# A change to a kernel

A Trainium2 kernel in Tile for eight cores. Each change is traced through the code before it is run; then its result is given, and at the end why.

## The inputs

From the reference program:

~~~python
kernel_name = 'mk_xattn_ffn_d1_seqx_r4_ec5ece'
~~~

The reference program's inputs, by name, type and shape, before any split over the cores:

~~~text
x: bfloat16 [8, 512, 256]
ctx_1024: bfloat16 [8, 1601, 256]
L0_xattn_Wq: bfloat16 [256, 256]
L0_xattn_bq: bfloat16 [256]
L0_xattn_Wk: bfloat16 [256, 256]
L0_xattn_bk: bfloat16 [256]
L0_xattn_Wv: bfloat16 [256, 256]
L0_xattn_bv: bfloat16 [256]
L0_xattn_Wo: bfloat16 [256, 256]
L0_xattn_bo: bfloat16 [256]
L0_ffn_w_gate: bfloat16 [704, 256]
L0_ffn_w_up: bfloat16 [704, 256]
L0_ffn_w_down: bfloat16 [256, 704]
~~~

## The kernel

This version passes the check below.

~~~python
from contextlib import ExitStack
import concourse.bass as bass
from concourse import mybir
from concourse.masks import make_identity
F32 = mybir.dt.float32
BF = mybir.dt.bfloat16
I32 = mybir.dt.int32
ALU = mybir.AluOpType
ACTF = mybir.ActivationFunctionType
AX = mybir.AxisListType
ALL = ("core_a", "core_b", "hbm")
B, S, D, SK, H, HD, FI = 8, 512, 256, 1601, 16, 16, 704
NT = 13
HORD = (0, 2, 4, 6, 1, 3, 5, 7)
GROUPS = [list(range(8))]
BIG = float(2**22)
SHRINK = 1.0 + 2.0**-20
def input_shard_spec():
    return {
        "x": (ALL, None, None),
        "ctx_1024": (ALL, None, None),
        "L0_ffn_w_gate": (ALL, None),
        "L0_ffn_w_up": (ALL, None),
        "L0_ffn_w_down": (ALL, None),
    }
def kernel(tc, ins, outs):
    nc = tc.nc
    ET = mybir.EngineType
    with tc.sbuf_pool(name="const", bufs=1) as cp, tc.sbuf_pool(
        name="work", bufs=3
    ) as wp, tc.sbuf_pool(name="pt", bufs=5) as ptp, tc.psum_pool(
        name="psM", bufs=1
    ) as psM, tc.tile_pool(
        name="dr", bufs=1, space=bass.MemoryType.DRAM
    ) as dp:
        with tc.manual_schedule(engines={ET.PE, ET.Activation, ET.DVE, ET.Pool}):
            _kernel(tc, nc, ins, outs, cp, wp, ptp, psM, dp)
def _kernel(tc, nc, ins, outs, cp, wp, ptp, psM, dp):
    x_d, ctx_d, out_d = ins["x"], ins["ctx_1024"], outs[0]
    V, A, G, T = nc.vector, nc.scalar, nc.gpsimd, nc.tensor
    xs = cp.tile([128, 4, D], BF, name="xs")
    xsrc = x_d[0].rearrange("(t p) d -> p t d", p=128)
    wnat = {k: cp.tile([128, 2, D], BF, name="n" + k) for k in ("Wq", "Wk", "Wv", "Wo")}
    cx = cp.tile([128, 12, D], BF, name="cx")
    cxl = cp.tile([65, D], BF, name="cxl")
    csrc = ctx_d[0, 0:1536].rearrange("(p t) d -> p t d", t=12)
    bcol = cp.tile([128, 4, 2], BF, name="bcol")
    bo_b = cp.tile([128, D], BF, name="bo_b")
    wsh = cp.tile([128, 3, 11, 16], BF, name="wsh")
    def wload(eng, k):
        eng.dma_start(out=wnat[k][:], in_=ins["L0_xattn_" + k][:, :].rearrange("(b p) d -> p b d", p=128))
    def bload(i, k):
        nc.sync.dma_start(
            out=bcol[:, i], in_=ins["L0_xattn_" + k][:].rearrange("(b p) -> p b", p=128), allow_slow_non_contiguous=True
        )
    nc.sync.dma_start(out=xs[:, 0:2], in_=xsrc[:, 0:2])
    wload(A, "Wq")
    nc.sync.dma_start(out=cx[:, 0:4], in_=csrc[:, 0:4])
    wload(A, "Wk")
    bload(0, "bq")
    bload(1, "bk")
    wload(nc.sync, "Wv")
    nc.sync.dma_start(out=cx[:, 4:8], in_=csrc[:, 4:8])
    nc.sync.dma_start(out=cx[:, 8:12], in_=csrc[:, 8:12])
    nc.sync.dma_start(out=cxl[:], in_=ctx_d[0, 1536:1601])
    nc.sync.dma_start(out=xs[:, 2:4], in_=xsrc[:, 2:4])
    for i, k in enumerate(("w_gate", "w_up", "w_down")):
        nc.sync.dma_start(
            out=wsh[:, i], in_=ins["L0_ffn_" + k][:, :].flatten().rearrange("(p n c) -> p n c", p=128, c=16)
        )
    wload(nc.sync, "Wo")
    bload(2, "bv")
    nc.sync.dma_start(out=bo_b[:], in_=ins["L0_xattn_bo"][:].unsqueeze(0).to_broadcast([128, D]))
    warm = cp.tile([128, 1], F32, name="warm")
    mhalf = cp.tile([128, 4], F32, name="mhalf")
    G.memset(mhalf[:], -0.5)
    A.activation(out=warm[:], in_=mhalf[:, 0:1], func=ACTF.Exp)
    ident = cp.tile([128, 128], BF, name="ident")
    make_identity(nc, ident[:])
    pi = cp.tile([128, 1], I32, name="pi")
    G.iota(pi[:], pattern=[[0, 1]], base=0, channel_multiplier=1)
    vaug = cp.tile([128, NT, H, HD + 1], BF, name="vaug")
    G.memset(vaug[:, :, :, HD : HD + 1], 1.0)
    V.tensor_scalar(out=pi[:], in0=pi[:], scalar1=16, scalar2=4, op0=ALU.bitwise_and, op1=ALU.logical_shift_right)
    msk = cp.tile([128, 2], F32, name="msk")
    V.tensor_copy(out=msk[:, 1:2], in_=pi[:])
    V.tensor_scalar(out=msk[:, 0:1], in0=msk[:, 1:2], scalar1=-1.0, scalar2=1.0, op0=ALU.mult, op1=ALU.add)
    bcf = cp.tile([128, 2, 2], F32, name="bcf")
    bqm = cp.tile([128, 2, 2], F32, name="bqm")
    def rstd(mv, n):
        ve = wp.tile([128, 2], F32, name="ve", tag="ve")
        r = wp.tile([128, 2], F32, name="rs", tag="rs")
        G.tensor_scalar(out=ve[:, :n], in0=mv[:, :n, 1], scalar1=1e-5, scalar2=1.0, op0=ALU.add, op1=ALU.mult)
        G.tensor_tensor(out=r[:, :n], in0=ve[:, :n], in1=mhalf[:, :n], op=ALU.pow)
        return r
    xn = cp.tile([128, 4, D], BF, name="xn")
    def ln1(t0):
        st = wp.tile([128, 2, 6], F32, name="st", tag="st")
        mv = wp.tile([128, 2, 2], F32, name="mv", tag="mv")
        for t in range(2):
            V.bn_stats(out=st[:, t], in_=xs[:, t0 + t])
        for t in range(2):
            V.bn_aggr(out=mv[:, t], in_=st[:, t])
        r1 = rstd(mv, 2)
        yield
        for t in range(2):
            V.tensor_scalar(
                out=xn[:, t0 + t], in0=xs[:, t0 + t], scalar1=mv[:, t, 0:1], scalar2=r1[:, t : t + 1], op0=ALU.subtract, op1=ALU.mult
            )
    def act_copy(out, in_):
        A.activation(out=out, in_=in_, func=ACTF.Copy)
    def dve_copy(out, in_):
        V.tensor_copy(out=out, in_=in_)
    wT = {k: cp.tile([128, 2, D], BF, name="T" + k) for k in wnat}
    xnT = cp.tile([128, 2, S], BF, name="xnT")
    qz = cp.tile([128, 2, 2, S], BF, name="qz")
    cT = cp.tile([128, 2, SK], BF, name="cT")
    kT = cp.tile([128, 2, SK], BF, name="kT")
    def m_tile(shape, dt, name):
        return psM.tile(shape, dt, name=name, tag="m")
    def wtrans(k, pt, copy):
        ps = pt([128, 2, 256], BF, "wtp")
        for ki in range(2):
            for ob in range(2):
                T.transpose(out=ps[:, ki, ob * 128 : ob * 128 + 128], in_=wnat[k][:, ob, ki * 128 : ki * 128 + 128], identity=ident[:])
        copy(wT[k][:], ps[:])
    def xtrans(t0, pt, copy):
        ps = pt([128, 2, 256], BF, "xtp")
        for ki in range(2):
            for t in range(2):
                T.transpose(out=ps[:, ki, t * 128 : t * 128 + 128], in_=xn[:, t0 + t, ki * 128 : ki * 128 + 128], identity=ident[:])
        copy(xnT[:, :, t0 * 128 : t0 * 128 + 256], ps[:])
    def qproj(b, q0, pt, split):
        ps = pt([128, 256], F32, "qps")
        for ki in range(2):
            T.matmul(ps[:], lhsT=wT["Wq"][:, ki, b * 128 : b * 128 + 128], rhs=xnT[:, ki, q0 : q0 + 256], start=ki == 0, stop=ki == 1)
        V.tensor_scalar(out=qz[:, b, 0, q0 : q0 + 256], in0=ps[:], scalar1=bcf[:, 0, b : b + 1], scalar2=msk[:, 0:1], op0=ALU.add, op1=ALU.mult)
        if split:
            A.activation(out=qz[:, b, 1, q0 : q0 + 256], in_=ps[:], func=ACTF.Identity, scale=msk[:, 1:2], bias=bqm[:, b, 1:2])
        else:
            V.tensor_scalar(out=qz[:, b, 1, q0 : q0 + 256], in0=ps[:], scalar1=bcf[:, 0, b : b + 1], scalar2=msk[:, 1:2], op0=ALU.add, op1=ALU.mult)
    def ctrans(c, pt, copies):
        n = 512 if c < 3 else 65
        o = c * 512
        ps = pt([128, 2, 512], BF, "ctp")
        for ki in range(2):
            for j in range(4 if c < 3 else 1):
                src = cx[:, 4 * c + j] if c < 3 else cxl[:]
                m = 128 if c < 3 else 65
                T.transpose(out=ps[:, ki, j * 128 : j * 128 + m], in_=src[:, ki * 128 : ki * 128 + 128], identity=ident[:m, :m])
        if len(copies) == 1:
            copies[0](cT[:, :, o : o + n], ps[:, :, :n])
        else:
            for ki in range(2):
                copies[ki](cT[:, ki, o : o + n], ps[:, ki, :n])
    def kproj(c, b, pt, act):
        n = 512 if c < 3 else 65
        o = c * 512
        ps = pt([128, 512], F32, "kps")
        for ki in range(2):
            T.matmul(ps[:, :n], lhsT=wT["Wk"][:, ki, b * 128 : b * 128 + 128], rhs=cT[:, ki, o : o + n], start=ki == 0, stop=ki == 1)
        if act:
            A.activation(out=kT[:, b, o : o + n], in_=ps[:, :n], func=ACTF.Identity, bias=bcf[:, 1, b : b + 1])
        else:
            V.tensor_scalar(out=kT[:, b, o : o + n], in0=ps[:, :n], scalar1=bcf[:, 1, b : b + 1], scalar2=None, op0=ALU.add)
    def vproj(t0, pt, copy):
        nj, m = (2, 128) if t0 < 12 else (1, 65)
        ps = pt([128, 2, H, HD], F32, "vps")
        for j in range(nj):
            kk = (t0 + j) * 128
            for ki in range(2):
                T.matmul(ps[:m, j], lhsT=cT[:, ki, kk : kk + m], rhs=wT["Wv"][:, ki], start=ki == 0, stop=ki == 1)
        copy(vaug[:m, t0 : t0 + nj, :, :HD], ps[:m, :nj])
    with tc.psum_pool(name="psP", bufs=6) as psP:
        def p_tile(shape, dt, name):
            return psP.tile(shape, dt, name=name, tag="p")
        ln = ln1(0)
        next(ln)
        wtrans("Wq", p_tile, act_copy)
        wtrans("Wk", p_tile, act_copy)
        ctrans(0, p_tile, (act_copy, dve_copy))
        for _ in ln:
            pass
        xtrans(0, p_tile, dve_copy)
        V.tensor_copy(out=bcf[:], in_=bcol[:, 0:2])
        V.tensor_tensor(out=bqm[:], in0=bcf[:, 0].unsqueeze(2).to_broadcast([128, 2, 2]), in1=msk[:].unsqueeze(1).to_broadcast([128, 2, 2]), op=ALU.mult)
        kproj(0, 0, p_tile, True)
        wtrans("Wv", p_tile, act_copy)
        qproj(0, 0, p_tile, True)
    def quant(src, dst, nb, floor, tag, last=False):
        P = 128
        am = wp.tile([P, nb], F32, name="am", tag="am" + tag)
        sc = wp.tile([P, nb], F32, name="sc", tag="sc" + tag)
        rs = wp.tile([P, nb], F32, name="rq", tag="rq" + tag)
        t = wp.tile([P, nb, 16], F32, name="qt", tag="qt" + tag)
        M = wp.tile([P, nb, 16], F32, name="qM", tag="qM" + tag)
        V.tensor_reduce(out=am[:], in_=src, axis=AX.X, op=ALU.max, apply_absolute_value=True)
        V.tensor_scalar(out=sc[:], in0=am[:], scalar1=1.0 / 6.0, scalar2=floor, op0=ALU.mult, op1=ALU.max)
        V.tensor_scalar(out=rs[:], in0=sc[:], scalar1=SHRINK, scalar2=None, op0=ALU.mult)
        V.reciprocal(out=rs[:], in_=rs[:])
        V.tensor_tensor(out=t[:], in0=src, in1=rs[:].unsqueeze(2).to_broadcast([P, nb, 16]), op=ALU.mult)
        V.tensor_scalar(out=M[:].bitcast(I32), in0=t[:].bitcast(I32), scalar1=0x7FFFFFFF, scalar2=None, op0=ALU.bitwise_and)
        V.tensor_scalar(out=M[:], in0=M[:], scalar1=1.0, scalar2=BIG, op0=ALU.max, op1=ALU.mult)
        E = V if last else G
        E.tensor_tensor(out=t[:], in0=t[:], in1=M[:], op=ALU.add)
        E.tensor_tensor(out=t[:], in0=t[:], in1=M[:], op=ALU.subtract)
        E.tensor_tensor(out=dst, in0=t[:], in1=sc[:].unsqueeze(2).to_broadcast([P, nb, 16]), op=ALU.mult)
    gT = cp.tile([128, 2, 2, FI], BF, name="gT")
    dT = cp.tile([128, 6, D], BF, name="dT")
    gn = [cp.tile([128, 6, D], BF, name="gn%d" % k) for k in range(2)]
    dn = cp.tile([128, 2, FI], BF, name="dn")
    def weights_gather():
        wq_s = cp.tile([128, 528], BF, name="wq_s")
        quant(wsh[:].rearrange("p k n c -> p (k n) c"), wq_s[:].rearrange("p (n c) -> p n c", c=16), 33, 1e-12, "w")
        wall = cp.tile([128, 8, 528], BF, name="wall")
        with tc.collective(replica_groups=GROUPS, shared_outs=[wall[:]], sems=1) as cc:
            inc = cc.remote_dma_broadcast_einops(wall[:], wq_s[:], remote_sem=cc.sems[0], repeat="R p f -> S p R f")
            cc.wait_inc(cc.sems[0], inc, acquire=[wall[:]])
        wd = dp.tile([3, 8, 128, 176], BF, name="wd")
        for k in range(3):
            nc.sync.dma_start(out=wd[k].rearrange("r p f -> p r f"), in_=wall[:, :, k * 176 : k * 176 + 176])
        wfl = wd[:].rearrange("k r p f -> k (r p f)")
        for k in range(2):
            gsrc = wfl[k].rearrange("(o d) -> o d", d=D)
            nc.sync.dma_start(out=gn[k][:, 0:5], in_=gsrc[0:640].rearrange("(t p) d -> p t d", p=128))
            nc.sync.dma_start(out=gn[k][0:64, 5], in_=gsrc[640:704])
        nc.sync.dma_start(out=dn[:], in_=wfl[2].rearrange("(b p i) -> p b i", b=2, p=128))
    def gtrans(k, ki):
        ps = m_tile([128, 768], BF, "gtp")
        for t in range(6):
            m = 128 if t < 5 else 64
            T.transpose(out=ps[:, t * 128 : t * 128 + m], in_=gn[k][:m, t, ki * 128 : ki * 128 + 128], identity=ident[:m, :m])
        V.tensor_copy(out=gT[:, ki, k], in_=ps[:, :FI])
    def dtrans(hh):
        ps = m_tile([128, 3, D], BF, "dtp")
        for t in range(3):
            m = 128 if hh * 3 + t < 5 else 64
            for b in range(2):
                T.transpose(out=ps[:m, t, b * 128 : b * 128 + 128], in_=dn[:, b, (hh * 3 + t) * 128 : (hh * 3 + t) * 128 + m], identity=ident[:])
        if hh == 0:
            V.tensor_copy(out=dT[:, 0:3], in_=ps[:])
        else:
            V.tensor_copy(out=dT[:, 3:5], in_=ps[:, 0:2])
            V.tensor_copy(out=dT[:64, 5], in_=ps[:64, 2])
    crow = cp.tile([128, D], F32, name="crow_sb")
    xr = cp.tile([128, 4, D], F32, name="xr")
    def const_row():
        ps = m_tile([128, D], F32, "crow")
        for ki in range(2):
            T.matmul(ps[:], lhsT=bcol[:, 2, ki : ki + 1].to_broadcast([128, 128]), rhs=wT["Wo"][:, ki], start=ki == 0, stop=ki == 1)
        V.tensor_tensor(out=crow[:], in0=ps[:], in1=bo_b[:], op=ALU.add)
        for t in range(4):
            G.tensor_tensor(out=xr[:, t], in0=xs[:, t], in1=crow[:], op=ALU.add)
    def rest():
        mt, dc = m_tile, dve_copy
        vproj(0, mt, dc)
        yield
        vproj(2, mt, dc)
        yield
        for c in (1, 2, 3):
            ctrans(c, mt, (dc,))
            yield
            kproj(c, 0, mt, False)
            yield
            vproj(4 * c, mt, dc)
            yield
            if c < 3:
                vproj(4 * c + 2, mt, dc)
                yield
        qproj(1, 0, mt, False)
        yield
        for c in range(4):
            kproj(c, 1, mt, False)
            yield
        weights_gather()
        yield
        yield
        ln = ln1(2)
        next(ln)
        yield
        yield
        for _ in ln:
            pass
        xtrans(2, mt, dc)
        yield
        qproj(0, 256, mt, False)
        yield
        qproj(1, 256, mt, False)
        yield
        wtrans("Wo", mt, dc)
        yield
        const_row()
        yield
        for k in range(2):
            for ki in range(2):
                gtrans(k, ki)
                yield
        for hh in range(2):
            dtrans(hh)
            yield
    def ffn(qt, O, last, psS):
        def pm(shape, dt, name):
            if last:
                return psS.tile(shape, dt, name=name, tag="S")
            return m_tile(shape, dt, name)
        def transp(src, nblk, name):
            ps = pm([128, nblk, 128], BF, name + "p")
            o = wp.tile([128, nblk, 128], BF, name=name, tag=name)
            for i in range(nblk):
                w = min(128, src.shape[1] - i * 128)
                T.transpose(out=ps[:w, i], in_=src[:, i * 128 : i * 128 + w], identity=ident[:])
                if w < 128:
                    V.tensor_copy(out=o[:, :i], in_=ps[:, :i])
                    V.tensor_copy(out=o[:w, i], in_=ps[:w, i])
                    return o
            V.tensor_copy(out=o[:], in_=ps[:])
            return o
        oT = transp(O, 2, "oT")
        yield
        ps = pm([128, D], F32, "aps")
        for ki in range(2):
            T.matmul(ps[:], lhsT=oT[:, ki], rhs=wT["Wo"][:, ki], start=ki == 0, stop=ki == 1)
        x2 = wp.tile([128, D], F32, name="x2", tag="x2")
        V.tensor_tensor(out=x2[:], in0=ps[:], in1=xr[:, qt], op=ALU.add)
        st = wp.tile([128, 6], F32, name="st2", tag="st2")
        mv = wp.tile([128, 1, 2], F32, name="mv2", tag="mv2")
        V.bn_stats(out=st[:], in_=x2[:])
        V.bn_aggr(out=mv[:, 0], in_=st[:])
        r = rstd(mv, 1)
        yield
        xm = wp.tile([128, 16, 16], F32, name="xm", tag="xm")
        V.tensor_scalar(out=xm[:].rearrange("p a b -> p (a b)"), in0=x2[:], scalar1=mv[:, 0, 0:1], scalar2=r[:, 0:1], op0=ALU.subtract, op1=ALU.mult)
        xq = wp.tile([128, D], BF, name="xq", tag="xq")
        quant(xm[:], xq[:].rearrange("p (a b) -> p a b", b=16), 16, 1e-12, "x", last)
        yield
        yield
        xT = transp(xq, 2, "xT")
        yield
        hq = wp.tile([128, FI], BF, name="hq", tag="hq")
        cw = FI // 4
        for hh in range(2):
            h2 = wp.tile([128, 22, 16], F32, name="h2", tag="h2")
            h2f = h2[:].rearrange("p a b -> p (a b)")
            for j in range(2):
                c = 2 * hh + j
                ps = pm([128, 2, 256], F32, "gu")
                for k in range(2):
                    for ki in range(2):
                        T.matmul(ps[:, k, :cw], lhsT=xT[:, ki], rhs=gT[:, ki, k, c * cw : c * cw + cw], start=ki == 0 and k == 0, stop=ki == 1, skip_group_check=True)
                th = wp.tile([128, cw], F32, name="th", tag="th")
                A.activation(out=th[:], in_=ps[:, 0, :cw], func=ACTF.Tanh, scale=0.5)
                V.scalar_tensor_tensor(out=th[:], in0=th[:], scalar=1.0, in1=ps[:, 0, :cw], op0=ALU.add, op1=ALU.mult)
                V.tensor_tensor(out=h2f[:, j * cw : j * cw + cw], in0=th[:], in1=ps[:, 1, :cw], op=ALU.mult)
                if j == 1:
                    quant(h2[:], hq[:, hh * 2 * cw : hh * 2 * cw + 2 * cw].rearrange("p (a b) -> p a b", b=16), 22, 2e-12, "h", last)
                yield
        yield
        hT = transp(hq, 6, "hT")
        yield
        ps = pm([128, D], F32, "dps")
        for t in range(6):
            m = 128 if t < 5 else 64
            T.matmul(ps[:], lhsT=hT[:m, t], rhs=dT[:m, t], start=t == 0, stop=t == 5)
        y = wp.tile([128, D], BF, name="y", tag="y")
        V.scalar_tensor_tensor(out=y[:], in0=ps[:], scalar=0.5, in1=x2[:], op0=ALU.mult, op1=ALU.add)
        ev = cp.tile([128, 8, D], BF, name="every%d" % qt)
        with tc.collective(replica_groups=GROUPS, shared_outs=[ev[:]], sems=1) as cc:
            inc = cc.remote_dma_broadcast_einops(ev[:], y[:], remote_sem=cc.sems[0], repeat="R p f -> S p R f")
            cc.wait_inc(cc.sems[0], inc, acquire=[ev[:]])
        nc.sync.dma_start(out=out_d[:, qt * 128 : qt * 128 + 128, :].rearrange("r p d -> p r d"), in_=ev[:])
    def make_groups():
        out = []
        for ci, (q0, n) in enumerate(((0, 256), (256, 128), (384, 128))):
            per = 512 // n
            for b in range(2):
                banks = []
                for c in range(3):
                    for hs in (HORD[:4], HORD[4:]):
                        for t0 in range(4 * c, 4 * c + 4, per):
                            for h in hs:
                                banks.append([(h, t0 + j, j * n) for j in range(per)])
                gs = [(banks[i : i + 3], 128, 512) for i in range(0, len(banks), 3)]
                tl = [[(2 * k, 12, 0), (2 * k + 1, 12, n)] for k in range(4)]
                gs += [(tl[0:2], 65, 2 * n), (tl[2:4], 65, 2 * n)]
                for i, g in enumerate(gs):
                    out.append((ci, q0, n, b, i == 0, i == len(gs) - 1) + g)
        return out
    es = ExitStack()
    psS = es.enter_context(tc.psum_pool(name="psS", bufs=2))
    groups = make_groups()
    pts = {}
    Os = {}
    acc = None
    def emit_qk(i):
        ci, q0, n, b, first, last, banks, rows, w = groups[i]
        sp = psS.tile([128, 3, 512], F32, name="S", tag="S")
        pt = ptp.tile([128, 3, 512], BF, name="P", tag="P")
        for bi, bank in enumerate(banks):
            for h, t, col in bank:
                r = 32 * (h // 2)
                T.matmul(
                    sp[:rows, bi, col : col + n],
                    lhsT=kT[r : r + 32, b, t * 128 : t * 128 + rows],
                    rhs=qz[r : r + 32, b, h % 2, q0 : q0 + n],
                    start=True,
                    stop=True,
                    tile_position=(r, 0),
                    skip_group_check=True,
                )
        nb = len(banks)
        A.activation(out=pt[:rows, :nb, :w], in_=sp[:rows, :nb, :w], func=ACTF.Exp, scale=0.25)
        pts[i] = pt
    def emit_av(i):
        nonlocal acc
        ci, q0, n, b, first, last, banks, rows, w = groups[i]
        nq = n // 128
        pt = pts.pop(i)
        if first:
            acc = psM.tile([128, nq, 8, HD + 1], F32, name="acc", tag="acc")
        st = first
        for bi, bank in enumerate(banks):
            for h, t, col in bank:
                for q in range(nq):
                    T.matmul(
                        acc[:, q, h],
                        lhsT=pt[:rows, bi, col + q * 128 : col + q * 128 + 128],
                        rhs=vaug[:rows, t, b * 8 + h],
                        start=st,
                        stop=t == 12,
                        skip_group_check=True,
                    )
                    st = False
        if last:
            if b == 0:
                Os[ci] = wp.tile([128, nq, D], BF, name="O", tag="O%d" % ci)
            rec = wp.tile([128, nq, 8], F32, name="rec", tag="rec%d" % nq)
            V.reciprocal(out=rec[:], in_=acc[:, :, :, HD])
            V.tensor_tensor(
                out=Os[ci][:, :, b * 128 : b * 128 + 128].rearrange("p q (h d) -> p q h d", d=HD),
                in0=acc[:, :, :, :HD],
                in1=rec[:].unsqueeze(3).to_broadcast([128, nq, 8, HD]),
                op=ALU.mult,
            )
            return b == 1
        return False
    side = [rest()]
    waiting = []
    turn = 0
    def run_side():
        nonlocal turn
        while side:
            g = side[turn % len(side)]
            try:
                next(g)
                turn += 1
                return
            except StopIteration:
                side.remove(g)
    def start_ffn(ci):
        if ci == 0:
            side.extend([ffn(0, Os[0][:, 0], False, psS), ffn(1, Os[0][:, 1], False, psS)])
        elif ci == 1:
            side.append(ffn(2, Os[1][:, 0], False, psS))
    emit_qk(0)
    emit_qk(1)
    run_side()
    run_side()
    queue = [0, 1]
    for i in range(2, len(groups) + 2):
        if i < len(groups):
            emit_qk(i)
            queue.append(i)
        k = 1 if len(queue) <= 3 else 2
        if queue and groups[queue[0]][4] and queue[0] > 0 and len(queue) == 3 and i < len(groups):
            k = 0
        done = None
        for _ in range(k):
            if queue:
                j = queue.pop(0)
                if emit_av(j):
                    done = groups[j][0]
        run_side()
        if done is not None:
            start_ffn(done)
    while queue:
        emit_av(queue.pop(0))
    while side:
        run_side()
    for _ in ffn(3, Os[2][:, 0], True, psS):
        pass
    es.close()
~~~

## The check

Each version is built for the chip and then run in the instruction-level simulator with its race detector on. The run must end, and the outputs must be finite and agree with the reference within bounds. A version can fail by a data race, a semaphore race, a deadlock, NaN or inf, wrong values, a read of memory that it has not written, or a refusal by the build. The simulator fills memory that was never written with NaN and refuses most reads of bytes that still belong to an earlier tile. Tile gives a tile its slot at its first write; tiles of one tag take their slots in the order in which the code first writes them, while other ready work may be reordered; a deadlock over slots is found when the kernel is built.

## Change 1, to the kernel above

~~~diff
--- before.py
+++ after.py
@@ -25,7 +25,6 @@
     }
 def kernel(tc, ins, outs):
     nc = tc.nc
-    ET = mybir.EngineType
     with tc.sbuf_pool(name="const", bufs=1) as cp, tc.sbuf_pool(
         name="work", bufs=3
     ) as wp, tc.sbuf_pool(name="pt", bufs=5) as ptp, tc.psum_pool(
@@ -33,10 +32,13 @@
     ) as psM, tc.tile_pool(
         name="dr", bufs=1, space=bass.MemoryType.DRAM
     ) as dp:
-        with tc.manual_schedule(engines={ET.PE, ET.Activation, ET.DVE, ET.Pool}):
-            _kernel(tc, nc, ins, outs, cp, wp, ptp, psM, dp)
+        _kernel(tc, nc, ins, outs, cp, wp, ptp, psM, dp)
 def _kernel(tc, nc, ins, outs, cp, wp, ptp, psM, dp):
     x_d, ctx_d, out_d = ins["x"], ins["ctx_1024"], outs[0]
+    ET = mybir.EngineType
+    every = {ET.PE, ET.Activation, ET.DVE, ET.Pool}
+    es = ExitStack()
+    es.enter_context(tc.manual_schedule(engines=every))
     V, A, G, T = nc.vector, nc.scalar, nc.gpsimd, nc.tensor
     xs = cp.tile([128, 4, D], BF, name="xs")
     xsrc = x_d[0].rearrange("(t p) d -> p t d", p=128)
@@ -54,9 +56,9 @@
             out=bcol[:, i], in_=ins["L0_xattn_" + k][:].rearrange("(b p) -> p b", p=128), allow_slow_non_contiguous=True
         )
     nc.sync.dma_start(out=xs[:, 0:2], in_=xsrc[:, 0:2])
-    wload(A, "Wq")
+    wload(A, "Wk")
     nc.sync.dma_start(out=cx[:, 0:4], in_=csrc[:, 0:4])
-    wload(A, "Wk")
+    wload(nc.sync, "Wq")
     bload(0, "bq")
     bload(1, "bk")
     wload(nc.sync, "Wv")
@@ -74,13 +76,17 @@
     warm = cp.tile([128, 1], F32, name="warm")
     mhalf = cp.tile([128, 4], F32, name="mhalf")
     G.memset(mhalf[:], -0.5)
+    pows = cp.tile([128, 2], F32, name="pows")
+    facs = cp.tile([128, 2], F32, name="facs")
+    for tl, v0, v1 in ((pows, -0.5, 0.5), (facs, 1.0 / 6.0, SHRINK)):
+        G.memset(tl[:, 0:1], v0)
+        G.memset(tl[:, 1:2], v1)
     A.activation(out=warm[:], in_=mhalf[:, 0:1], func=ACTF.Exp)
     ident = cp.tile([128, 128], BF, name="ident")
     make_identity(nc, ident[:])
     pi = cp.tile([128, 1], I32, name="pi")
     G.iota(pi[:], pattern=[[0, 1]], base=0, channel_multiplier=1)
     vaug = cp.tile([128, NT, H, HD + 1], BF, name="vaug")
-    G.memset(vaug[:, :, :, HD : HD + 1], 1.0)
     V.tensor_scalar(out=pi[:], in0=pi[:], scalar1=16, scalar2=4, op0=ALU.bitwise_and, op1=ALU.logical_shift_right)
     msk = cp.tile([128, 2], F32, name="msk")
     V.tensor_copy(out=msk[:, 1:2], in_=pi[:])
@@ -176,18 +182,19 @@
             return psP.tile(shape, dt, name=name, tag="p")
         ln = ln1(0)
         next(ln)
-        wtrans("Wq", p_tile, act_copy)
+        G.memset(vaug[:, :, :, HD : HD + 1], 1.0)
         wtrans("Wk", p_tile, act_copy)
         ctrans(0, p_tile, (act_copy, dve_copy))
+        wtrans("Wq", p_tile, act_copy)
         for _ in ln:
             pass
-        xtrans(0, p_tile, dve_copy)
         V.tensor_copy(out=bcf[:], in_=bcol[:, 0:2])
         V.tensor_tensor(out=bqm[:], in0=bcf[:, 0].unsqueeze(2).to_broadcast([128, 2, 2]), in1=msk[:].unsqueeze(1).to_broadcast([128, 2, 2]), op=ALU.mult)
         kproj(0, 0, p_tile, True)
-        wtrans("Wv", p_tile, act_copy)
+        xtrans(0, p_tile, dve_copy)
         qproj(0, 0, p_tile, True)
-    def quant(src, dst, nb, floor, tag, last=False):
+        wtrans("Wv", p_tile, dve_copy)
+    def quant(src, dst, nb, floor, tag):
         P = 128
         am = wp.tile([P, nb], F32, name="am", tag="am" + tag)
         sc = wp.tile([P, nb], F32, name="sc", tag="sc" + tag)
@@ -201,10 +208,9 @@
         V.tensor_tensor(out=t[:], in0=src, in1=rs[:].unsqueeze(2).to_broadcast([P, nb, 16]), op=ALU.mult)
         V.tensor_scalar(out=M[:].bitcast(I32), in0=t[:].bitcast(I32), scalar1=0x7FFFFFFF, scalar2=None, op0=ALU.bitwise_and)
         V.tensor_scalar(out=M[:], in0=M[:], scalar1=1.0, scalar2=BIG, op0=ALU.max, op1=ALU.mult)
-        E = V if last else G
-        E.tensor_tensor(out=t[:], in0=t[:], in1=M[:], op=ALU.add)
-        E.tensor_tensor(out=t[:], in0=t[:], in1=M[:], op=ALU.subtract)
-        E.tensor_tensor(out=dst, in0=t[:], in1=sc[:].unsqueeze(2).to_broadcast([P, nb, 16]), op=ALU.mult)
+        G.tensor_tensor(out=t[:], in0=t[:], in1=M[:], op=ALU.add)
+        G.tensor_tensor(out=t[:], in0=t[:], in1=M[:], op=ALU.subtract)
+        G.tensor_tensor(out=dst, in0=t[:], in1=sc[:].unsqueeze(2).to_broadcast([P, nb, 16]), op=ALU.mult)
     gT = cp.tile([128, 2, 2, FI], BF, name="gT")
     dT = cp.tile([128, 6, D], BF, name="dT")
     gn = [cp.tile([128, 6, D], BF, name="gn%d" % k) for k in range(2)]
@@ -298,13 +304,15 @@
         for hh in range(2):
             dtrans(hh)
             yield
-    def ffn(qt, O, last, psS):
-        def pm(shape, dt, name):
-            if last:
-                return psS.tile(shape, dt, name=name, tag="S")
-            return m_tile(shape, dt, name)
+    def gather(qt, y):
+        ev = cp.tile([128, 8, D], BF, name="every%d" % qt)
+        with tc.collective(replica_groups=GROUPS, shared_outs=[ev[:]], sems=1) as cc:
+            inc = cc.remote_dma_broadcast_einops(ev[:], y[:], remote_sem=cc.sems[0], repeat="R p f -> S p R f")
+            cc.wait_inc(cc.sems[0], inc, acquire=[ev[:]])
+        nc.sync.dma_start(out=out_d[:, qt * 128 : qt * 128 + 128, :].rearrange("r p d -> p r d"), in_=ev[:])
+    def ffn(qt, O):
         def transp(src, nblk, name):
-            ps = pm([128, nblk, 128], BF, name + "p")
+            ps = m_tile([128, nblk, 128], BF, name + "p")
             o = wp.tile([128, nblk, 128], BF, name=name, tag=name)
             for i in range(nblk):
                 w = min(128, src.shape[1] - i * 128)
@@ -317,7 +325,7 @@
             return o
         oT = transp(O, 2, "oT")
         yield
-        ps = pm([128, D], F32, "aps")
+        ps = m_tile([128, D], F32, "aps")
         for ki in range(2):
             T.matmul(ps[:], lhsT=oT[:, ki], rhs=wT["Wo"][:, ki], start=ki == 0, stop=ki == 1)
         x2 = wp.tile([128, D], F32, name="x2", tag="x2")
@@ -331,7 +339,7 @@
         xm = wp.tile([128, 16, 16], F32, name="xm", tag="xm")
         V.tensor_scalar(out=xm[:].rearrange("p a b -> p (a b)"), in0=x2[:], scalar1=mv[:, 0, 0:1], scalar2=r[:, 0:1], op0=ALU.subtract, op1=ALU.mult)
         xq = wp.tile([128, D], BF, name="xq", tag="xq")
-        quant(xm[:], xq[:].rearrange("p (a b) -> p a b", b=16), 16, 1e-12, "x", last)
+        quant(xm[:], xq[:].rearrange("p (a b) -> p a b", b=16), 16, 1e-12, "x")
         yield
         yield
         xT = transp(xq, 2, "xT")
@@ -339,35 +347,32 @@
         hq = wp.tile([128, FI], BF, name="hq", tag="hq")
         cw = FI // 4
         for hh in range(2):
-            h2 = wp.tile([128, 22, 16], F32, name="h2", tag="h2")
-            h2f = h2[:].rearrange("p a b -> p (a b)")
+            g_s = wp.tile([128, 2 * cw], F32, name="g_s", tag="g_s")
+            a_s = wp.tile([128, 2 * cw], F32, name="a_s", tag="a_s")
             for j in range(2):
                 c = 2 * hh + j
-                ps = pm([128, 2, 256], F32, "gu")
+                ps = m_tile([128, 2, 256], F32, "gu")
                 for k in range(2):
                     for ki in range(2):
                         T.matmul(ps[:, k, :cw], lhsT=xT[:, ki], rhs=gT[:, ki, k, c * cw : c * cw + cw], start=ki == 0 and k == 0, stop=ki == 1, skip_group_check=True)
-                th = wp.tile([128, cw], F32, name="th", tag="th")
-                A.activation(out=th[:], in_=ps[:, 0, :cw], func=ACTF.Tanh, scale=0.5)
-                V.scalar_tensor_tensor(out=th[:], in0=th[:], scalar=1.0, in1=ps[:, 0, :cw], op0=ALU.add, op1=ALU.mult)
-                V.tensor_tensor(out=h2f[:, j * cw : j * cw + cw], in0=th[:], in1=ps[:, 1, :cw], op=ALU.mult)
-                if j == 1:
-                    quant(h2[:], hq[:, hh * 2 * cw : hh * 2 * cw + 2 * cw].rearrange("p (a b) -> p a b", b=16), 22, 2e-12, "h", last)
+                V.tensor_copy(out=g_s[:, j * cw : j * cw + cw], in_=ps[:, 0, :cw])
+                V.tensor_tensor(out=a_s[:, j * cw : j * cw + cw], in0=g_s[:, j * cw : j * cw + cw], in1=ps[:, 1, :cw], op=ALU.mult)
                 yield
+            h2 = wp.tile([128, 22, 16], F32, name="h2", tag="h2")
+            A.activation(out=g_s[:], in_=g_s[:], func=ACTF.Tanh, scale=0.5)
+            V.scalar_tensor_tensor(out=h2[:].rearrange("p a b -> p (a b)"), in0=g_s[:], scalar=1.0, in1=a_s[:], op0=ALU.add, op1=ALU.mult)
+            quant(h2[:], hq[:, hh * 2 * cw : hh * 2 * cw + 2 * cw].rearrange("p (a b) -> p a b", b=16), 22, 2e-12, "h")
+        yield
         yield
         hT = transp(hq, 6, "hT")
         yield
-        ps = pm([128, D], F32, "dps")
+        ps = m_tile([128, D], F32, "dps")
         for t in range(6):
             m = 128 if t < 5 else 64
             T.matmul(ps[:], lhsT=hT[:m, t], rhs=dT[:m, t], start=t == 0, stop=t == 5)
         y = wp.tile([128, D], BF, name="y", tag="y")
         V.scalar_tensor_tensor(out=y[:], in0=ps[:], scalar=0.5, in1=x2[:], op0=ALU.mult, op1=ALU.add)
-        ev = cp.tile([128, 8, D], BF, name="every%d" % qt)
-        with tc.collective(replica_groups=GROUPS, shared_outs=[ev[:]], sems=1) as cc:
-            inc = cc.remote_dma_broadcast_einops(ev[:], y[:], remote_sem=cc.sems[0], repeat="R p f -> S p R f")
-            cc.wait_inc(cc.sems[0], inc, acquire=[ev[:]])
-        nc.sync.dma_start(out=out_d[:, qt * 128 : qt * 128 + 128, :].rearrange("r p d -> p r d"), in_=ev[:])
+        gather(qt, y)
     def make_groups():
         out = []
         for ci, (q0, n) in enumerate(((0, 256), (256, 128), (384, 128))):
@@ -385,7 +390,8 @@
                 for i, g in enumerate(gs):
                     out.append((ci, q0, n, b, i == 0, i == len(gs) - 1) + g)
         return out
-    es = ExitStack()
+    es.close()
+    es.enter_context(tc.manual_schedule(engines={ET.Activation}))
     psS = es.enter_context(tc.psum_pool(name="psS", bufs=2))
     groups = make_groups()
     pts = {}
@@ -443,6 +449,106 @@
             )
             return b == 1
         return False
+    def ffn_tail(qt, O):
+        bk = psS.tile([128, 3, 512], F32, name="bk", tag="S")
+        gu = psS.tile([128, 3, 2, 256], F32, name="gub", tag="S")
+        A.activation(out=warm[:], in_=mhalf[:, 0:1], func=ACTF.Silu)
+        def transp(src, dst, ps, w):
+            for i in range(2):
+                wi = min(128, w - 128 * i)
+                T.matmul(ps[:wi, i * 128 : i * 128 + 128], lhsT=src[:, i * 128 : i * 128 + wi], rhs=ident[:], start=True, stop=True, skip_group_check=True)
+        oT = wp.tile([128, 2, 128], BF, name="oTl", tag="oTl")
+        transp(O, oT, bk[:, 0], 256)
+        V.tensor_copy(out=oT[:, 0], in_=bk[:, 0, 0:128])
+        act_copy(oT[:, 1], bk[:, 0, 128:256])
+        for ki in range(2):
+            T.matmul(bk[:, 1, 0:256], lhsT=oT[:, ki], rhs=wT["Wo"][:, ki], start=ki == 0, stop=ki == 1)
+        x2 = wp.tile([128, D], F32, name="x2l", tag="x2l")
+        V.tensor_tensor(out=x2[:], in0=bk[:, 1, 0:256], in1=xr[:, qt], op=ALU.add)
+        st = wp.tile([128, 6], F32, name="stl", tag="stl")
+        mv = wp.tile([128, 2], F32, name="mvl", tag="mvl")
+        V.bn_stats(out=st[:], in_=x2[:])
+        V.bn_aggr(out=mv[:], in_=st[:])
+        xc = wp.tile([128, 16, 16], F32, name="xc", tag="xc")
+        V.tensor_scalar(out=xc[:].rearrange("p a b -> p (a b)"), in0=x2[:], scalar1=mv[:, 0:1], scalar2=None, op0=ALU.subtract)
+        ve = wp.tile([128, 1], F32, name="vel", tag="vel")
+        r = wp.tile([128, 2], F32, name="rl", tag="rl")
+        G.tensor_scalar(out=ve[:], in0=mv[:, 1:2], scalar1=1e-5, scalar2=1.0, op0=ALU.add, op1=ALU.mult)
+        G.tensor_tensor(out=r[:], in0=ve[:].to_broadcast([128, 2]), in1=pows[:], op=ALU.pow)
+        G.tensor_tensor(out=r[:], in0=r[:], in1=facs[:], op=ALU.mult)
+        def quant2(src, dst, nb, tag, late, r):
+            am = wp.tile([128, nb], F32, name="am", tag="am" + tag)
+            sc = wp.tile([128, nb], F32, name="sc", tag="sc" + tag)
+            rs = wp.tile([128, nb], F32, name="rq", tag="rq" + tag)
+            t = wp.tile([128, nb, 16], F32, name="qt", tag="qt" + tag)
+            M = wp.tile([128, nb, 16], F32, name="qM", tag="qM" + tag)
+            full = [128, nb, 16]
+            V.tensor_reduce(out=am[:], in_=src, axis=AX.X, op=ALU.max, apply_absolute_value=True)
+            V.tensor_scalar(out=sc[:], in0=am[:], scalar1=1.0 / 6.0 if r is None else r[:, 0:1], scalar2=1e-12, op0=ALU.mult, op1=ALU.max)
+            V.tensor_scalar(out=rs[:], in0=sc[:], scalar1=SHRINK if r is None else r[:, 1:2], scalar2=None, op0=ALU.mult)
+            V.reciprocal(out=rs[:], in_=rs[:])
+            (V if late else G).tensor_tensor(out=t[:], in0=src, in1=rs[:].unsqueeze(2).to_broadcast(full), op=ALU.mult)
+            A.activation(out=M[:], in_=t[:], func=ACTF.Abs, scale=BIG)
+            yield
+            V.scalar_tensor_tensor(out=t[:], in0=M[:], scalar=BIG, in1=t[:], op0=ALU.max, op1=ALU.add)
+            V.scalar_tensor_tensor(out=t[:], in0=M[:], scalar=BIG, in1=t[:], op0=ALU.max, op1=ALU.subtract)
+            if late:
+                V.scalar_tensor_tensor(out=dst, in0=t[:], scalar=-1.0, in1=sc[:].unsqueeze(2).to_broadcast(full), op0=ALU.mult, op1=ALU.mult)
+            else:
+                G.tensor_tensor(out=dst, in0=t[:], in1=sc[:].unsqueeze(2).to_broadcast(full), op=ALU.mult)
+        xq = wp.tile([128, D], BF, name="xql", tag="xql")
+        for _ in quant2(xc[:], xq[:].rearrange("p (a b) -> p a b", b=16), 16, "xl", True, r):
+            pass
+        xT = wp.tile([128, 2, 128], BF, name="xTl", tag="xTl")
+        transp(xq, xT, bk[:, 2], 256)
+        V.tensor_copy(out=xT[:, 0], in_=bk[:, 2, 0:128])
+        act_copy(xT[:, 1], bk[:, 2, 128:256])
+        hq = wp.tile([128, FI], BF, name="hql", tag="hql")
+        s = wp.tile([128, FI], F32, name="sl", tag="sl")
+        h = wp.tile([128, 44, 16], F32, name="hl", tag="hl")
+        cws = (256, 256, 192)
+        def project(c):
+            o, cw = c * 256, cws[c]
+            for k in range(2):
+                for ki in range(2):
+                    T.matmul(gu[:, c, k, :cw], lhsT=xT[:, ki], rhs=gT[:, ki, k, o : o + cw], start=ki == 0 and k == 0, stop=ki == 1, skip_group_check=True)
+            A.activation(out=s[:, o : o + cw], in_=gu[:, c, 0, :cw], func=ACTF.Silu)
+        def hidden(c):
+            o, cw = c * 256, cws[c]
+            hf = h[:].rearrange("p a b -> p (a b)")
+            V.tensor_tensor(out=hf[:, o : o + cw], in0=s[:, o : o + cw], in1=gu[:, c, 1, :cw], op=ALU.mult)
+            g = quant2(h[:, o // 16 : (o + cw) // 16], hq[:, o : o + cw].rearrange("p (a b) -> p a b", b=16), cw // 16, "hl%d" % c, c == 2, None)
+            next(g)
+            return g
+        hT = wp.tile([128, 6, 128], BF, name="hTl", tag="hTl")
+        def down(c):
+            ps = bk[:, (2, 0, 2)[c]]
+            transp(hq[:, c * 256 : c * 256 + cws[c]], hT, ps, cws[c])
+            if c < 2:
+                act_copy(hT[:, 2 * c : 2 * c + 2], ps[:, 0:256].rearrange("p (a b) -> p a b", b=128))
+            else:
+                act_copy(hT[:, 4], ps[:, 0:128])
+                V.tensor_copy(out=hT[:64, 5], in_=ps[:64, 128:256])
+            for t in (2 * c, 2 * c + 1):
+                m = 128 if t < 5 else 64
+                T.matmul(bk[:, 1, 0:256], lhsT=hT[:m, t], rhs=dT[:m, t], start=t == 0, stop=t == 5)
+        for c in range(3):
+            project(c)
+        g0 = hidden(0)
+        g1 = hidden(1)
+        for _ in g0:
+            pass
+        g2 = hidden(2)
+        for _ in g1:
+            pass
+        down(0)
+        for _ in g2:
+            pass
+        down(1)
+        down(2)
+        y = wp.tile([128, D], BF, name="yl", tag="yl")
+        V.tensor_tensor(out=y[:], in0=bk[:, 1, 0:256], in1=x2[:], op=ALU.add)
+        gather(qt, y)
     side = [rest()]
     waiting = []
     turn = 0
@@ -458,9 +564,9 @@
                 side.remove(g)
     def start_ffn(ci):
         if ci == 0:
-            side.extend([ffn(0, Os[0][:, 0], False, psS), ffn(1, Os[0][:, 1], False, psS)])
+            side.extend([ffn(0, Os[0][:, 0]), ffn(1, Os[0][:, 1])])
         elif ci == 1:
-            side.append(ffn(2, Os[1][:, 0], False, psS))
+            side.append(ffn(2, Os[1][:, 0]))
     emit_qk(0)
     emit_qk(1)
     run_side()
@@ -486,6 +592,6 @@
         emit_av(queue.pop(0))
     while side:
         run_side()
-    for _ in ffn(3, Os[2][:, 0], True, psS):
-        pass
+    with tc.manual_schedule(engines=every):
+        ffn_tail(3, Os[2][:, 0])
     es.close()
~~~

### Trace

1. The hunks, in order.
 - `kernel`/`_kernel`: `manual_schedule` moves into an `ExitStack` named `es`.
 - Loads: `Wk` goes on the Activation queue, `Wq` on sync.
 - `pows`, `facs`: two [128,2] F32 tiles; the `vaug` ones-memset moves after `next(ln)`.
 - Prologue: order of `wtrans`, `xtrans`, `kproj`, `qproj` in the six `p` slots.
 - `quant`: `last` is removed, so its rounding is always on G.
 - `gather`: the broadcast and output store, factored out.
 - `ffn`: only tag `m`; `th` is replaced by `g_s` and `a_s`, [128,352] F32.
 - Schedule: `es.close()`, then Activation only; `every` is re-entered around the tail.
 - `ffn_tail`: two tag-`S` tiles, many `work` tags, `quant2`, Silu.
 - Calls lose their old arguments.

2. Prologue. Does any moved read precede its data? `kproj(0, 0, ...)` reads `wT["Wk"]`, `cT` and `bcf`. These are written by `wtrans("Wk")`, `ctrans(0)` and `V.tensor_copy(out=bcf[:], ...)`, all traced before it. `qproj(0,0)` reads `wT["Wq"]`, `xnT` and `bqm`, also traced earlier. `wT["Wv"]` is written before `rest()` reaches `vproj`. The `vaug` ones column is written before any `emit_av`. Each order holds by traced dependency.

3. `p` slots. The first writes are Wk, ctrans, Wq, kps, xtp, qps, then Wtp for Wv as the seventh. The `ctp` tile is 2·512·2 = 2048 bytes, one bank. The seventh takes the first tile's slot after `act_copy` has read it. The manual order on PE puts that write after nothing that needs Wv, so no cycle appears.

4. PSUM. During the middle, `psS` holds 2 × 3 banks, with `m` and `acc` at one each: acc for nq=2 is 2·8·17·4 = 1088 bytes. That is eight. In the tail `bk` is 3·512·4 = 6144 bytes, and `gu` is 3·2·256·4 = 6144 bytes. Each fits a three-bank `S` slot. Both slots come free when the last `Exp` activations have read them, and those are issued earlier.

5. Bank 1 of `bk`: does a later `start` damage the down sum? `aps` uses `bk[:, 1, 0:256]`; `x2` reads it. The next writer is `down(0)` with `start=t == 0`, then t=1..5 without it. The transposes use `bk[:, (2, 0, 2)[c]]`, never bank 1. The Trainium skill's PSUM page confines the clearing to the output's bank and quadrants. Closed.

6. Two transposes in one bank each use `start=True`. The second clears bits, not data, by the same page, and nothing accumulates later on the first half. Closed. For c=2, w=192 gives wi=128 then 64. The copies read `ps[:, 0:128]` and `ps[:64, 128:256]`, exactly what was written. `hT[:m, 5]` with m=64 is likewise written.

7. `gu`: three banks, one per c. For c=2, cw=192 writes columns 0..191 of each half. Only k=0, ki=0 has `start`; k=1 finds clear bits and overwrites. Silu and the V multiply read `[:cw]`. Closed.

8. LN scaling: `r` is (var+eps)^-0.5 and ^0.5, times 1/6 and SHRINK. `sc` = am·rstd/6, and `rs` = sc·std·SHRINK = am/6·SHRINK, then its reciprocal. `t` = xc/rs matches the old quotient. `pows` and `facs` are written on G first. The operands are SBUF F32, legal on G. Closed.

9. Silu: the old product was g(1+tanh(g/2))·u = 2·silu(g)·u, then 0.5 after the down matmul with floor 2e-12. The tail uses silu(g)·u, floor 1e-12, and a plain add. Consistent. In `ffn`, `a_s` is g·u and `h2` = (tanh+1)·a_s, the old value. `g_s` is overwritten only after both products read it.

10. Sign of the rounding in `quant2`. The old code did t+M, then t−M, giving +q. The new lines are
 `V.scalar_tensor_tensor(out=t[:], in0=M[:], scalar=BIG, in1=t[:], op0=ALU.max, op1=ALU.add)` and the same with `op1=ALU.subtract`.
 The operand order is (in0 op0 scalar) op1 in1, as `y` uses it with 0.5. With t=2.3: M=|t|·BIG, max(M,BIG)=K, first line K+q, second line K−(K+q) = −q. Is the minus undone?

11. The late branch undoes it: `scalar=-1.0 ... op0=ALU.mult, op1=ALU.mult` gives +q·sc. The other branch is `G.tensor_tensor(out=dst, in0=t[:], in1=sc[:]..., op=ALU.mult)`, with no minus. `sc` is a max with 1e-12, hence positive. `rs` is a positive multiple of it, inverted. `src` enters `t` unnegated. `dst` is therefore −q·sc when `late` is false.

12. Who calls it with `late` false? `xq` passes True. `hidden(c)` passes `c == 2`, so c=0 and c=1 (columns 0..511 of 704) are negated and c=2 is right. Could the consumers compensate? `transp` multiplies by `ident`, `act_copy` copies, `dT` is the same tile used by `ffn`, and `y` adds `bk` and `x2`. No minus exists. Rows 384..511 of each core get x2 − d0 − d1 + d2.

13. Size of the effect: eight of eleven 64-column groups of the FFN sum flip, in a quarter of the output. The values stay finite. The weight scale and the check's bounds are not printed, so a tiny FFN term could hide it.

14. SBUF growth. New `work` tags at three slots each: `sl` and `hl` 8448 each, `hql` 4224, the `qt`/`qM` pairs of hl0..2 16896, those of xl 6144, `hTl` 4608, `xc` and `x2l` 3072 each, four 512-byte tiles 6144. That is about 61,000 bytes, plus about 6,300 from `g_s`/`a_s` less `th`. The old tiles come to roughly 175,000. With three slots reserved for every tag the total is about 242,000, above the roughly 208 KiB usable. Tags such as `sl` have only one tile in the whole kernel; whether three slots are reserved for them is not shown. A refusal is possible, not established.

15. Schedules and semaphores. `gather` keeps its own `sems=1` and `every%d` tile per qt, with the same acquire. PE, DVE and Pool are freely scheduled in the middle, with Tile's semaphores ordering accesses. The PSUM page's collision rule for shared banks is met by tracked dependencies: in `bk`, V and A read different halves of bank 0 inside one tile, which Tile serializes. Generator use closes too: `next(g)` stops at the single `yield`, and each of g0, g1, g2 is drained before its `down`.

16. Weighing. The missing minus in the G branch holds on every schedule and gives finite, wrong rows for the last 128 queries. Refusal for space would come earlier, but rests on an unshown reservation rule. The forecast is wrong values, with refusal as the main alternative.

Verdict before the run: it gives wrong values (chance of passing: 12 in 100).

### Result

The version was refused by the build.

~~~text
ValueError: Not enough space for pool "work" with 131.625 kb per partition, max_allocated=0 in MemoryType.SB. There was 114.28125 kb per partition left
Pool allocated at kernel.py:35
~~~

## Trying a fix

Step 14 found it: pool "work" needs 131.625 kb, three slots per tag, against 114.28125 kb left. The tail's tags hold one tile each, so `ffn_tail` needs one slot per tag. Step 11 also found the hidden sign fault; `sc` must be negated when `late` is false.

~~~diff
--- before.py
+++ after.py
@@ -450,5 +450,5 @@
             return b == 1
         return False
-    def ffn_tail(qt, O):
+    def ffn_tail(qt, O, wp):
         bk = psS.tile([128, 3, 512], F32, name="bk", tag="S")
         gu = psS.tile([128, 3, 2, 256], F32, name="gub", tag="S")
@@ -489,4 +489,6 @@
             V.reciprocal(out=rs[:], in_=rs[:])
             (V if late else G).tensor_tensor(out=t[:], in0=src, in1=rs[:].unsqueeze(2).to_broadcast(full), op=ALU.mult)
+            if not late:
+                V.tensor_scalar(out=sc[:], in0=sc[:], scalar1=-1.0, scalar2=None, op0=ALU.mult)
             A.activation(out=M[:], in_=t[:], func=ACTF.Abs, scale=BIG)
             yield
@@ -593,5 +595,5 @@
     while side:
         run_side()
-    with tc.manual_schedule(engines=every):
-        ffn_tail(3, Os[2][:, 0])
+    with tc.sbuf_pool(name="tail", bufs=1) as lp, tc.manual_schedule(engines=every):
+        ffn_tail(3, Os[2][:, 0], lp)
     es.close()
~~~

Per slot, the tail's tags take 21,248 bytes and the others 23,680. One and three slots give 92,288 bytes, and `pt` adds 15,360: 107,648 against 117,024 left. No tail tag is written by a second tile, so one slot cannot deadlock. The negated `sc` is written after `rs` has read it. The nested schedule, Silu and the freer middle were hidden by the refusal and remain the risk. Chance of passing: 77 in 100.

The patched version passed the check.

The run confirms that the build now takes the kernel and that its values pass; the patched version was not run on a chip. The patch cures the fault: the new tail is kept, and no overlap is given up, since each tail tag holds one tile. No run tested the negated `sc` alone, so that hunk is not proven. The `w` scratch of `quant`, also used once, could likewise take one slot per tag.

## Why change 1 failed

In this kernel a pool's `bufs` is charged to each tag at its padded size, however many tiles carry the tag. Before the change the last `ffn` reused the tags of the earlier ones, so `work` took 64,704 bytes and that last call added none.

The second rule is one of sign: K − (K + q) is −q, so every later branch must supply one minus. By the code the branch with `late` false supplied none.

On a chip. The build refuses this version, so no program exists and nothing reaches a chip.

The trace in hindsight. Step 14 found the overflow and then set it aside: "whether three slots are reserved for them is not shown". Yet its own total of about 242,000 bytes stood far above 208 KiB, and `name="work", bufs=3` is printed beside tags that each get their own slots. The doubt about the reservation should not have outweighed that margin. Its tail figure of about 61,000 also left out the small statistics and scale tiles; the full figure is 63,744.

Step 16 then ranked a fault of values above a refusal that must come first, since a build that fails yields nothing to compare.

The second fault, in steps 10 to 12, stands by the code, though no run showed it: the refusal came first, and the patched version mends both at once. There `sc` is negated after `rs` has read it, so for `c` 0 and 1 the product has the right sign again.

To carry over. When a change adds run-once tiles under new tags to a pool with several buffers, multiply every padded tag size by `bufs`, add the other pools, and compare with the usable SBUF. If that total is clearly over, rank the refusal before any fault of values.
